# A change to a kernel

A Trainium2 kernel in raw Bass. Each change is traced through the code before it is run; then its result is given, and at the end why.

## The inputs

From the reference program:

~~~python
kernel_name = 'mk_xattn_ffn_d2_seqx_r8_496b78'
~~~

The reference program's inputs, by name, type and shape:

~~~text
x: float32 [64, 64, 256]
ctx_2048: float32 [64, 64, 256]
mask_BxS2_ik0: int32 [64, 64]
L0_xattn_W_q: float32 [64, 512]
L0_xattn_W_kv: float32 [64, 1024]
L0_xattn_W_out: float32 [512, 64]
L0_xattn_b_out: float32 [64]
L0_ffn_gate_w: float32 [16, 256]
L0_ffn_w1: float32 [16, 64, 256]
L0_ffn_w2: float32 [16, 256, 64]
L0_ffn_w3: float32 [16, 64, 256]
L0_ffn_ws_gate: float32 [256, 256]
L0_ffn_ws_up: float32 [256, 256]
L0_ffn_ws_down: float32 [256, 256]
L0_ffn_shared_gate_w: float32 [1, 256]
L1_xattn_Wq: float32 [256, 256]
L1_xattn_bq: float32 [256]
L1_xattn_Wk: float32 [256, 256]
L1_xattn_bk: float32 [256]
L1_xattn_Wv: float32 [256, 256]
L1_xattn_bv: float32 [256]
L1_xattn_Wo: float32 [256, 256]
L1_xattn_bo: float32 [256]
L1_xattn_ln_gamma: float32 [256]
L1_xattn_ln_beta: float32 [256]
L1_xattn_residual_scale: float32 []
L1_ffn_gate_w: float32 [32, 256]
L1_ffn_gate_b: float32 [32]
L1_ffn_w_gate: float32 [32, 256, 128]
L1_ffn_b_gate: float32 [32, 128]
L1_ffn_w_up: float32 [32, 256, 128]
L1_ffn_b_up: float32 [32, 128]
L1_ffn_w_down: float32 [32, 128, 256]
L1_ffn_b_down: float32 [32, 256]
~~~

## The kernel

This version passes the check below. Parts that the changes do not touch are left out, as marked.

~~~python
import concourse.bass as bass
from concourse import mybir
from contextlib import ExitStack
F32 = mybir.dt.float32
BF16 = mybir.dt.bfloat16
I32 = mybir.dt.int32
ALU = mybir.AluOpType
ACT = mybir.ActivationFunctionType
AX = mybir.AxisListType
P = 128
B, S, H = 64, 64, 256
T = B * S
NT = T // P
KT = H // P
EPS = 1e-5
A_HEADS = 8
A_DH = 64
A_N = H
LEAD = 2
class Phase:
    def __init__(self, ctx, nc, name):
        self.ctx, self.nc, self.name = ctx, nc, name
# ... lines 23 to 28 left out
    def sbuf(self, name, shape, dt=F32):
        return self.ctx.enter_context(self.nc.sbuf_tensor(f"{self.name}_{name}", shape, dt))
    def psum(self, name, shape, dt=F32):
        return self.ctx.enter_context(self.nc.psum_tensor(f"{self.name}_{name}", shape, dt))
    def sem(self, name):
        semaphore = self.nc.alloc_semaphore(f"{self.name}_{name}")
        self.semaphores.append(semaphore)
        return semaphore
def setup_attention_weights(nc, ins, sb):
    with ExitStack() as ctx:
        ph = Phase(ctx, nc, "fold")
# ... lines 40 to 43 left out
        ps = ph.psum("ps_fold", [P, 2, A_HEADS * S])
# ... lines 45 to 47 left out
        copied = ph.sem("copied")
        block = ctx.enter_context(nc.Block())
        @block.sync
        def _(sp):
            for c in range(2):
                sp.dma_start(wq[:, :, c, :], ins["wq"]).then_inc(weights_in, 16)
                sp.dma_start(wv[:, :, c, :], ins["wv"]).then_inc(weights_in, 16)
                sp.dma_start(sb["b_out"][c * S:(c + 1) * S, :], ins["b_out"]).then_inc(weights_in, 16)
            sp.dma_start(wk[:, :, :], ins["wk"]).then_inc(weights_in, 16)
            sp.dma_start(wo[:, :, :], ins["wo"]).then_inc(weights_in, 16)
        @block.gpsimd
        def _(pool):
            pool.memset(sb["minus_half"][:, :], -0.5)
            pool.memset(sb["onesf"][:, :], 1.0)
            pool.memset(sb["ident"][:, :], 0.0).then_inc(zeroed, 1)
            pool.wait_ge(zeroed, 1)
            pool.affine_select(out=sb["ident"][:, :], in_=sb["ident"][:, :], compare_op=ALU.not_equal, fill=1.0,
                               base=0, pattern=[[-1, P]], channel_multiplier=1).then_inc(zeroed, 1)
        @block.tensor
        def _(pe):
            pe.wait_ge(weights_in, 16 * 8)
            for h in range(A_HEADS):
                nc.tensor.matmul(ps[:, 0, h * S:(h + 1) * S], wq[:, h, :, :].rearrange("d c s -> d (c s)"),
                                 wk[:, h, :], start=True, stop=True)
            for h in range(A_HEADS):
                last = nc.tensor.matmul(ps[:, 1, h * S:(h + 1) * S], wv[:, h, :, :].rearrange("d c s -> d (c s)"),
                                        wo[:, h, :], start=True, stop=True)
# ... lines 75 to 95 stand in the diff
        xn = ph.sbuf("xn", [P, 2, A_N])
        stats = ph.sbuf("stats", [P, 6])
        mv = ph.sbuf("mean_var", [P, 2])
        vare = ph.sbuf("var_eps", [P, 1])
        rstd = ph.sbuf("rstd", [P, 1])
        q_sb = ph.sbuf("q_sb", [P, 2, A_N])
        prob = ph.sbuf("prob", [P, 2, 4, A_N])
        negmax = ph.sbuf("negmax", [P, 2, 4])
# ... lines 104 to 115 stand in the diff
        q_made, q_ready = ph.sem("q_made"), ph.sem("q_ready")
# ... lines 117 to 145 stand in the diff
            load(0, 1)
            for into, source in later:
# ... lines 148 to 246 stand in the diff
                step_done(act, rsum_ready, it, r - 2)
                for c in range(4):
                    last = nc.scalar.activation(prob[:, r % 2, c, :], ps_s[:, r % 2, c, :], ACT.Exp,
# ... lines 250 to 281 stand in the diff
                nc.vector.bn_aggr(mv[:, :], stats[:, :]).then_inc(ln_steps, 1)
                dve.wait_ge(ln_steps, base + 2)
# ... lines 284 to 292 stand in the diff
                step_done(dve, s_made, it, r)
                step_done(dve, exp_ready, it, r - 2)
                nc.vector.tensor_reduce(negmax[:, r % 2, :], ps_s[:, r % 2, :, :], AX.X, ALU.max,
                                        negate=True).then_inc(max_ready, 1)
            def reciprocals(it, r):
                step_done(dve, exp_ready, it, r)
                step_done(dve, prob_ready, it, r - 2)
# ... lines 300 to 342 stand in the diff
                step_done(pool, rsum_ready, it, r)
                nc.gpsimd.tensor_tensor(prob[:, r % 2, :, :], prob[:, r % 2, :, :],
                                        rsum[:, r % 2, :].unsqueeze(2).to_broadcast([P, 4, A_N]),
# ... lines 346 to 358 stand in the diff
                    step(it, r)
            for r in range(BODY):
                step(NT // 2 - 1, r)
GT = 4
NG = NT // GT
GN = GT * P
# ... lines 365 to 389 left out
def setup_constants(nc, ins, sb, moes):
    m0, m1 = moes
    TERMS = 3
    with ExitStack() as ctx:
        ph = Phase(ctx, nc, "const")
# ... lines 395 to 439 left out
        def _(sp):
            sp.dma_start(rest[:, 0, :], ins["bias_gu1"]).then_inc(bias_in, 16)
            sp.wait_ge(split, 2 * TERMS - 1)
            sp.wait_ge(zeroed, 2)
            sp.dma_start(sb["b_down"][0:m1.E, :], ins["b_down1"]).then_inc(spread, 16)
# ... lines 445 to 447 left out
def block_tables(nc, sb, m, later=(), later_loaded=None):
    E, NB = m.E, m.NB
    with ExitStack() as ctx:
        ph = Phase(ctx, nc, f"{m.name}_tables")
# ... lines 452 to 459 left out
        ps = ph.psum("ps_tables", [P, 4, 512])
# ... lines 461 to 467 left out
        def _(pe):
            nc.tensor.matmul(ps[0:E, 0, 0:1], m.total[:, :], sb["ones"][:, 0:1], start=True, stop=True)
            nc.tensor.matmul(ps[0:1, 1, 0:E], sb["ones"][:, 0:1], m.total[:, :], start=True, stop=True).then_inc(pe_done, 1)
            pe.wait_ge(dve_done, 5)
            nc.tensor.matmul(ps[0:E, 2, 0:1], sb["upto"][0:E, 0:E], blocks[:, :], start=True, stop=True)
            nc.tensor.matmul(ps[:, 2, 128:128 + E], blocks_wide[:, :], sb["before"][0:E, 0:E], start=True, stop=True)\
# ... lines 474 to 476 left out
            nc.tensor.matmul(ps[0:1, 3, 256:256 + NB], blocks[:, :], below[:, :], start=True, stop=True).then_inc(pe_done, 1)
        def pad(eng, first):
            eng.wait_ge(tables_ready, 1)
            with eng.Fori(0, E // 2) as e:
                at = eng.value_load(m.pad_row[0:1, bass.ds(e * 2 + first, 1)], min_val=0, max_val=(E - 1) * m.CAP + T)
                eng.dma_start(m.rows_in[bass.ds(at, P), :], sb["zeros"][:, :]).then_inc(padded[first], 16)
# ... lines 483 to 487 left out
        def _(dve):
            dve.wait_ge(pe_done, 1)
            nc.vector.tensor_scalar(count[:, 0:1], ps[0:E, 0, 0:1], float(P - 1), None, ALU.add).then_inc(dve_done, 1)
            nc.vector.tensor_tensor(m.pad_row[:, :], ps[0:1, 1, 0:E], m.region[0:1, 0, :], ALU.add).then_inc(tables_ready, 1)
# ... lines 492 to 499 left out
            nc.vector.tensor_copy(count[:, 1:2], ps[0:E, 2, 0:1]).then_inc(tables_ready, 1)
# ... lines 501 to 505 left out
            nc.vector.tensor_reduce(esum[:, :], wexp[:, :, :], AX.X, ALU.add).then_inc(dve_done, 1)
# ... lines 507 to 512 left out
            nc.vector.tensor_scalar(m.block_expert[:, :], ps[0:1, 3, 0:NB], float(E - 1), None, ALU.min).then_inc(dve_done, 1)
            nc.vector.tensor_scalar(row[:, 0, :], ps[0:1, 3, 0:NB], float(m.CAP), None, ALU.mult).then_inc(dve_done, 1)
            nc.vector.tensor_tensor(row[:, 1, :], sb["block_iota"][0:1, 0:NB], ps[0:1, 3, 256:256 + NB], ALU.subtract).then_inc(dve_done, 1)
            dve.wait_ge(dve_done, 12)
            nc.vector.scalar_tensor_tensor(out=m.block_row[:, :], in0=row[:, 1, :], scalar=float(P), in1=row[:, 0, :],
                                           op0=ALU.mult, op1=ALU.add).then_inc(dve_done, 1)
# ... lines 519 to 526 left out
def experts(nc, sb, m, w_gu, w_down, bias, up_ones, activate):
    NB, I = m.NB, m.I
    BODY = 4
    NI = NB // (2 * BODY)
    with ExitStack() as ctx:
        ph = Phase(ctx, nc, f"{m.name}_experts")
# ... lines 533 to 540 left out
        ps_y = ph.psum("ps_y", [P, 2, 2, H])
# ... lines 542 to 544 left out
        x_made, x_ready = ph.sem("x_made"), ph.sem("x_ready")
# ... lines 546 to 548 left out
        y_made, y_ready = ph.sem("y_made"), ph.sem("y_ready")
# ... lines 550 to 553 left out
        def done(eng, s, it, r):
            eng.wait_ge(s, it * BODY + (r + 1 + LD))
        def exists(it, r):
            return not isinstance(it, int) or 0 <= it * BODY + r < NB // 2
        def run(eng, step):
            for r in range(-2, BODY + 1):
                step(0, r)
            with eng.Fori(1, NI - 1) as it:
                for r in range(1, BODY + 1):
                    step(it, r)
            for r in range(1, BODY + 1):
                step(NI - 1, r)
        @block.sync
        def _(sp):
            top = m.E * m.CAP + (m.spare - 1) * P
            def load(it, r):
# ... lines 570 to 575 left out
                for b in range(2):
                    sp.dma_start(rows[:, r % BODY, b, :], m.rows_in[bass.ds(at[b], P), :]).then_inc(rows_loaded[r % BODY], 16)
# ... lines 578 to 583 left out
        def _(pe):
            pe.wait_ge(opened, 1)
            loaded = {}
# ... lines 587 to 592 left out
            def step(it, r):
# ... lines 594 to 623 left out
                        last = nc.tensor.transpose(ps_a[0:I, b * P:(b + 1) * P], work[:, r % 2, 3, b, :], sb["ident"][:, :])
                    last.then_inc(at_made, 1)
                if exists(it, r - 1):
# ... lines 627 to 634 left out
                    last.then_inc(y_made, 1)
            run(pe, step)
        @block.scalar
        def _(act):
            act.wait_ge(opened, 1)
            def step(it, r):
                if exists(it, r + 2):
# ... lines 642 to 644 left out
                    nc.scalar.activation(rows_t[:, q % 2, :, :, :], ps_x[:, q % 2, :, :, :], ACT.Copy).then_inc(x_ready, 1)
                if exists(it, r + 1):
                    activate.function(nc, act, done, it, r + 1, ps_gu, work, act_sems)
                if exists(it, r):
                    done(act, at_made, it, r)
                    done(act, y_made, it, r - 2)
                    nc.scalar.activation(act_t[0:I, r % 2, :, :], ps_a[0:I, 0:2 * P].rearrange("p (b t) -> p b t", b=2),
                                         ACT.Copy).then_inc(at_ready, 1)
            run(act, step)
        @block.vector
        def _(dve):
            dve.wait_ge(opened, 1)
            def step(it, r):
                def copy_out():
                    if exists(it, r - 1):
                        q = r - 1
                        done(dve, y_made, it, q)
                        if not (isinstance(it, int) and it * BODY + q < 2):
                            dve.wait_ge(rows_stored[q % 2], it * (8 * BODY) + 16 * (q // 2))
                        nc.vector.tensor_copy(outs[:, q % 2, :, :], ps_y[:, q % 2, :, :]).then_inc(y_ready, 1)
                if exists(it, r + 1):
                    activate.product(nc, dve, done, it, r + 1, ps_gu, work, act_sems, BODY, copy_out)
                else:
                    copy_out()
# ... lines 669 to 728 left out
class Routing:
    def __init__(self, ctx, nc, sb, m, wg, bias):
        ph = Phase(ctx, nc, f"{m.name}_routing")
        E, K = m.E, m.K
        self.nc, self.sb, self.m, self.wg, self.bias = nc, sb, m, wg, bias
# ... lines 734 to 744 left out
        self.ps = ph.psum("ps_logits", [P, 512])
# ... lines 746 to 755 left out
    STEPS = 9
    def step_done(self, dve, it, q, n):
        dve.wait_ge(self.steps, it * (2 * self.STEPS) + (self.STEPS * q + n))
# ... lines 759 to 765 left out
    def choose(self, dve, it, q, done):
        nc, m, K, E = self.nc, self.m, self.m.K, self.m.E
        done(dve, self.logits_made, it, q)
        ps = self.ps[:, 0:GT * self.W].rearrange("p (j e) -> p j e", j=GT)
# ... lines 770 to 802 left out
        nc, sb, m, E = self.nc, self.sb, self.m, self.m.E
# ... lines 804 to 806 left out
            nc.tensor.matmul(out, sb["before"][:, :], self.mask[:, j, :], start=True, stop=False)
# ... lines 808 to 851 left out
def shared_expert(nc, sb, m, w):
    with ExitStack() as ctx:
        ph = Phase(ctx, nc, "shared")
        x_sb = sb["x"]
# ... lines 856 to 859 left out
        xn = ph.sbuf("xn", [P, 2, GT, H])
# ... lines 861 to 866 left out
        ps_o = ph.psum("ps_o", [P, 2, H])
# ... lines 868 to 871 left out
        rstd_ready, xn_ready = ph.sem("rstd_ready"), ph.sem("xn_ready")
# ... lines 873 to 877 left out
        o_made = [ph.sem("o_made0"), ph.sem("o_made1")]
        x_ready = [ph.sem("x_ready0"), ph.sem("x_ready1")]
# ... lines 880 to 882 left out
        def exists(it, q):
            return not isinstance(it, int) or it * 2 + q < NG
# ... lines 885 to 887 left out
            def transposes(it, q):
                done(pe, xn_ready, it, q)
                done(pe, xt_ready, it, q - 1)
                for j in range(GT):
                    for kt in range(KT):
                        last = nc.tensor.transpose(ps_x[:, kt, j * P:(j + 1) * P], xn[:, q % 2, j, kt * P:(kt + 1) * P],
                                                   sb["ident"][:, :])
                last.then_inc(xt_made, 1)
# ... lines 896 to 916 left out
            def step(it, q):
                done(pe, xt_ready, it, q)
                rt.make_logits(pe, it, q, xt[:, q % 2, :, :], done)
                gate_up_half(it, q, 0)
                gate_up_half(it, q, 1)
                rt.make_ranks(pe, it, q, done)
                if exists(it, q + 1):
                    transposes(it, q + 1)
                down(it, q, 0)
                down(it, q, 1)
# ... lines 927 to 941 left out
            def step(it, q):
                done(act, rt.logits_ready, it, q)
                done(act, x_ready[1], it, q - 1)
                nc.scalar.activation(sg[:, :], rt.logits[:, :, m.E], ACT.Sigmoid).then_inc(sg_ready, 1)
                for f in range(2):
                    done(act, gu_made[f], it, q)
                    done(act, h_ready[f], it, q - 1)
                    nc.scalar.activation(silu[:, f, :], ps_gu[:, f, 0, :], ACT.Silu).then_inc(silu_ready[f], 1)
                if exists(it, q + 1):
                    copy_xt(it, q + 1)
# ... lines 952 to 1003 left out
            def step(it, q):
                if exists(it, q + 1):
                    norm_deviation(nc, pool, sb, it, q + 1, vare, rstd, norm_steps, xn_ready, rstd_ready, done)
                if exists(it, q) and not (isinstance(it, int) and it * 2 + q == 0):
                    rt.mark_sent(pool, it, q - 1)
                rt.scatter(pool, it, q, xn[:, q % 2, :, :], range(GT), done)
# ... lines 1010 to 1018 left out
def norm_statistics(nc, dve, x_sb, it, q, stats, mv, vare, norm_steps, passed):
    base = it * 6 + 3 * q
    for j in range(GT):
        last = nc.vector.bn_stats(stats[:, j, :], x_sb[:, bass.ds((it * 2 + q) * GT + j, 1), :].rearrange("p a n -> p (a n)"))
    last.then_inc(norm_steps, 1)
    dve.wait_ge(norm_steps, base + 1)
    dve.sem_inc(passed, 1)
    for j in range(GT):
        last = nc.vector.bn_aggr(mv[:, j, :], stats[:, j, :])
    last.then_inc(norm_steps, 1)
    dve.wait_ge(norm_steps, base + 2)
    nc.vector.tensor_scalar(vare[:, :], mv[:, :, 1], EPS, None, ALU.add).then_inc(norm_steps, 1)
# ... lines 1031 to 1035 left out
def norm_apply(nc, dve, x_sb, it, q, mv, rstd, xn, rstd_ready, xn_ready, done, free):
    done(dve, rstd_ready, it, q)
    free()
    for j in range(GT):
        last = nc.vector.tensor_scalar(xn[:, j, :],
                                       x_sb[:, bass.ds((it * 2 + q) * GT + j, 1), :].rearrange("p a n -> p (a n)"),
                                       mv[:, j, 0:1], rstd[:, j:j + 1], ALU.subtract, ALU.mult)
    last.then_inc(xn_ready, 1)
# ... lines 1044 to 1068 left out
def combine0(nc, sb, m):
    K = m.K
    with ExitStack() as ctx:
        ph = Phase(ctx, nc, "combine0")
# ... lines 1073 to 1095 left out
        def _(dve):
# ... lines 1097 to 1103 left out
            def tile(it, q, j):
# ... lines 1105 to 1110 left out
                for k in range(K):
                    into = x if k == K - 1 else acc[:, j, k % 2, :]
                    add = x if k == 0 else acc[:, j, (k - 1) % 2, :]
# ... lines 1114 to 1132 left out
C_HALF = C_HEADS // KT
VW = C_DH + 1
def attention1(nc, ins, sb, m, w):
    with ExitStack() as ctx:
        ph = Phase(ctx, nc, "attn1")
        x_sb, ident = sb["x"], sb["ident"]
# ... lines 1139 to 1163 left out
        ps_s = ph.psum("ps_s", [P, KT, 512])
# ... lines 1165 to 1169 left out
        loaded = [ph.sem("ct_loaded0"), ph.sem("ct_loaded1")]
# ... lines 1171 to 1185 left out
        BODY = 2 * GT
# ... lines 1187 to 1203 left out
        def run(eng, step):
            for r in range(BODY):
                step(0, r)
            with eng.Fori(1, NG // 2 - 1) as it:
                for r in range(BODY):
                    step(it, r)
            for r in range(BODY + 2 * GT + 2):
                step(NG // 2 - 1, r)
# ... lines 1212 to 1230 left out
        def _(pe):
# ... lines 1232 to 1234 left out
            def values(it, r, u):
                ct_loaded(it, r // GT)
                use_done(pe, bank_free, it, u - 1)
                for kt in range(KT):
                    last = nc.tensor.matmul(ps_q[:, 0:H], ct[:, (r // GT) % 2, kt, (r % GT) * P:(r % GT + 1) * P],
                                            w["v"][:, kt, :], start=(kt == 0), stop=(kt == KT - 1))
                last.then_inc(bank_made, 1)
            def project(it, q, f, u, weights, source):
                use_done(pe, bank_free, it, u - 1)
                for kt in range(KT):
                    last = nc.tensor.matmul(ps_q[:, :], weights[:, kt, f * P:(f + 1) * P], source[:, kt, :],
                                            start=(kt == 0), stop=(kt == KT - 1))
                last.then_inc(bank_made, 1)
# ... lines 1248 to 1265 left out
            def transposes(it, q, source, ready, free, made):
                gdone(pe, ready, it, q)
                for s, d in free:
                    gdone(pe, s, it, q + d)
                for j in range(GT):
                    for kt in range(KT):
                        last = nc.tensor.transpose(ps_x[:, kt, j * P:(j + 1) * P], source[:, j, kt * P:(kt + 1) * P], ident[:, :])
                last.then_inc(made, 1)
# ... lines 1274 to 1280 left out
            def outputs(it, r):
                tdone(pe, exp_ready, it, r)
                use_done(pe, bank_free, it, value_use(r - 2))
                tdone(pe, heads_ready, it, r - 1)
                for h in range(C_HALF):
                    for f in range(KT):
                        hh = f * C_HALF + h
                        last = nc.tensor.matmul(ps_pv[f * S:(f + 1) * S, h * 2 * VW:(h + 1) * 2 * VW],
                                                probs[:, r % 2, f, h * S:(h + 1) * S],
                                                v_bd[:, r % 4, hh, :, :].rearrange("p b d -> p (b d)"), start=True, stop=True)
                last.then_inc(pv_made, 1)
# ... lines 1292 to 1335 left out
        def _(act):
# ... lines 1337 to 1350 left out
            def copy_transposed(it, q, out, made, ready, reader):
                gdone(act, made, it, q)
                reader(it, q)
                last = nc.scalar.activation(out[:, :, :], ps_x[:, :, :], ACT.Copy)
                last.then_inc(ready, 1)
# ... lines 1356 to 1389 left out
        def _(dve):
# ... lines 1391 to 1401 left out
            def copy_values(it, r, u):
                use_done(dve, bank_made, it, u)
                tdone(dve, pv_made, it, r - 4)
                for b in range(2):
                    half = slice(b * S, (b + 1) * S)
                    last = nc.vector.tensor_tensor(v_bd[half, r % 4, :, b, 0:C_DH],
                                                   ps_q[half, 0:H].rearrange("p (h d) -> p h d", h=C_HEADS),
                                                   w["bv"][half, :].rearrange("p (h d) -> p h d", h=C_HEADS), ALU.add)
                last.then_inc(bank_free, 1)
# ... lines 1411 to 1420 left out
            def normalise(it, r):
                tdone(dve, pv_made, it, r)
                ps = ps_pv[:, 0:C_HALF * 2 * VW].rearrange("p (h b v) -> p h b v", h=C_HALF, b=2)
# ... lines 1424 to 1430 left out
            def delta_statistics(it, r):
# ... lines 1432 to 1442 left out
                nc.vector.tensor_scalar(vare_d[:, r % 2:r % 2 + 1], mv_d[:, r % 2, 1:2], w["rs"][:, 1:2], EPS,
                                        ALU.mult, ALU.add).then_inc(steps_d, 1)
            def residual(it, r):
                tile = x_sb[:, bass.ds(it * BODY + r, 1), :].rearrange("p a n -> p (a n)")
                tdone(dve, rstd_d_ready, it, r)
                tdone(dve, xb_ready, it, r)
                tdone(dve, x_ready, it, r - 1)
                nc.vector.scalar_tensor_tensor(out=scaled[:, :], in0=delta[:, r % 2, :], scalar=mv_d[:, r % 2, 0:1],
                                               in1=w["gamma"][:, :], op0=ALU.subtract, op1=ALU.mult).then_inc(scaled_ready, 1)
                tdone(dve, scaled_ready, it, r)
                nc.vector.scalar_tensor_tensor(out=tile, in0=scaled[:, :], scalar=rstd_d[:, r % 2:r % 2 + 1],
                                               in1=xb[:, r % 2, :], op0=ALU.mult, op1=ALU.add).then_inc(x_ready, 1)
# ... lines 1455 to 1496 left out
        def _(pool):
# ... lines 1498 to 1511 left out
            def add_beta(it, r):
                tdone(pool, scaled_ready, it, r - 2)
                tdone(pool, x_ready, it, r - 2)
                nc.gpsimd.tensor_tensor(xb[:, r % 2, :], x_sb[:, bass.ds(it * BODY + r, 1), :].rearrange("p a n -> p (a n)"),
                                        w["beta"][:, :], ALU.add).then_inc(xb_ready, 1)
# ... lines 1517 to 1547 left out
def setup_attention1(nc, ins, sb, w):
    with ExitStack() as ctx:
        ph = Phase(ctx, nc, "setup1")
        mask_i = ph.sbuf("mask_i", [P, NT], I32)
        rs = ph.sbuf("rs_in", [P, 1])
        loaded, steps, masked = ph.sem("weights_loaded"), ph.sem("scale_steps"), ph.sem("mask_steps")
# ... lines 1554 to 1556 left out
        def _(sp):
            for n in names:
                sp.dma_start(w[n][:, :, :], ins["w_" + n]).then_inc(loaded, 16)
            for n in ("bq", "bk"):
                sp.dma_start(w[n][:, :], ins[n]).then_inc(loaded, 16)
            for n in ("bv", "bo", "beta", "gamma", "gate_b"):
                sp.dma_start(w[n][:, :], ins[n].broadcast_to([P, w[n].shape[1]])).then_inc(loaded, 16)
            sp.dma_start(rs[:, :], ins["rs"].broadcast_to([P, 1])).then_inc(loaded, 16)
            sp.dma_start(mask_i[:, :], ins["mask"]).then_inc(loaded, 16)
        @block.vector
        def _(dve):
            dve.wait_ge(loaded, 16 * 14)
# ... lines 1569 to 1593 left out
def combine1(nc, sb, m, out):
    K, E = m.K, m.E
    with ExitStack() as ctx:
        ph = Phase(ctx, nc, "combine1")
# ... lines 1598 to 1604 left out
        ps_t = ph.psum("ps_t", [P, GT, P])
# ... lines 1606 to 1635 left out
                        last = nc.tensor.transpose(ps_t[0:E, j, :], by_expert[:, j, :], sb["ident"][:, :])
# ... lines 1637 to 1644 left out
        def _(act):
            act.wait_ge(opened, 1)
            with act.Fori(0, NG // 2) as it:
                for q in range(2):
                    act.wait_ge(we_t_made, it * 2 + (q + 1))
                    nc.scalar.activation(by_expert_t[0:E, q, :, :], ps_t[0:E, :, :], ACT.Copy).then_inc(we_t_ready, 1)
        @block.vector
        def _(dve):
# ... lines 1653 to 1656 left out
            def stage(it, q):
# ... lines 1658 to 1669 left out
                nc.vector.tensor_reduce(by_expert[:, :, :], weighted[:, :, :].rearrange("p (j k) e -> p j e k", j=GT),
                                        AX.X, ALU.add).then_inc(weight_steps, 1)
            def tile(it, q, j):
# ... lines 1673 to 1679 left out
                nc.vector.tensor_tensor(acc[:, j, 1, :], x, ps_b[:, j, 0:H], ALU.add).then_inc(steps, 1)
# ... lines 1681 to 1699 left out
            dve.wait_ge(used, NT + GT)
        @block.sync
        def _(sp):
# ... lines 1703 to 1707 left out
            sp.wait_ge(stored, 16 * NT)
def build_program(nc, ins, out):
    with ExitStack() as ctx:
# ... lines 1711 to 1714 left out
        sb = dict(x=sbt("x_sb", [P, NT, H]), ident=sbt("ident", [P, P]), minus_half=sbt("minus_half", [P, 1]),
# ... lines 1716 to 1719 left out
                  b_out=sbt("b_out", [P, 1]))
# ... lines 1721 to 1728 left out
        with ExitStack() as layer0:
# ... lines 1730 to 1734 left out
            w_gu0 = sb0("w_gu0", [P, m0.E, KT, 2 * m0.I])
            w_down0 = sb0("w_down0", [P, m0.E, H])
            sb["w_down0"] = w_down0
            later = [(w0["gate"][:, :, :], ins["w0_gate"]), (w0["shared_in"][:, :, :, :], ins["shared_in"]),
                     (w0["shared_out"][:, :, :], ins["shared_out"]), (w_gu0[:, :, :, :], ins["w_gu0"]),
                     (w_down0[0:m0.I, :, :], ins["w_down0"]), (w_down1[:, :, :], ins["w_down1"])]
# ... lines 1741 to 1748 stand in the diff
                later += [(m.rows_in[m.E * m.CAP:m.E * m.CAP + m.spare * P, :].rearrange("(c p) h -> p c h", p=P),
                           sb["zeros"][:, :].unsqueeze(1).to_broadcast([P, m.spare, H])) for m in (m0, m1)]
                attention0(nc, ins, sb, later, later_loaded)
            wait_for(nc, later_loaded, 16 * len(later))
            shared_expert(nc, sb, m0, w0)
            block_tables(nc, sb, m0)
            experts(nc, sb, m0, w_gu0, w_down0, None, None, Swish)
            combine0(nc, sb, m0)
        attention1(nc, ins, sb, m1, w1)
        with nc.sbuf_tensor("w_gu1", [P, m1.E, KT, 2 * m1.I], F32) as w_gu1:
            half = m1.E // 2
            block_tables(nc, sb, m1, [(w_gu1[:, c:c + half, :, :], ins["w_gu1"][:, c:c + half, :, :]) for c in (0, half)],
# ... lines 1761 to 1769 left out
def _heads(w):
    return w.reshape(64, 8, 64).transpose(2, 1, 0)
def _rows(w):
    return w.T.reshape(KT, P, -1).transpose(1, 0, 2)
def _layouts(a):
    import numpy as np
    w_k, w_v = np.split(a["L0_xattn_W_kv"], 2, axis=1)
    e0, e1 = a["L0_ffn_w1"].shape[0], a["L1_ffn_w_gate"].shape[0]
    gu0 = np.concatenate([a["L0_ffn_w1"], a["L0_ffn_w3"]], axis=1).transpose(0, 2, 1)
# ... lines 1779 to 1784 stand in the diff
        "shared_in": np.stack([_rows(a["L0_ffn_ws_gate"]), _rows(a["L0_ffn_ws_up"])], axis=1),
        "shared_out": _rows(a["L0_ffn_ws_down"]),
        "w_gu0": gu0.reshape(e0, KT, P, -1).transpose(2, 0, 1, 3),
        "w_down0": a["L0_ffn_w2"].transpose(2, 0, 1),
        "ctx_t": a["ctx_2048"].reshape(T, H).T.reshape(KT, P, T).transpose(1, 0, 2),
        "mask": a["mask_BxS2_ik0"].reshape(NT, P).T,
        "w_q": _rows(a["L1_xattn_Wq"]), "w_k": _rows(a["L1_xattn_Wk"]), "w_v": _rows(a["L1_xattn_Wv"]),
        "w_o": _rows(a["L1_xattn_Wo"]), "w_gate": _rows(a["L1_ffn_gate_w"]),
        "bq": a["L1_xattn_bq"].reshape(KT, P).T, "bk": a["L1_xattn_bk"].reshape(KT, P).T,
        "bv": a["L1_xattn_bv"].reshape(1, H), "bo": a["L1_xattn_bo"].reshape(1, H),
        "beta": a["L1_xattn_ln_beta"].reshape(1, H), "gamma": a["L1_xattn_ln_gamma"].reshape(1, H),
        "gate_b": a["L1_ffn_gate_b"].reshape(1, -1), "rs": a["L1_xattn_residual_scale"].reshape(1, 1),
        "w_gu1": gu1.reshape(e1, KT, P, -1).transpose(2, 0, 1, 3),
# ... lines 1798 to 1800 left out
def kernel(**inputs):
# ... lines 1802 to 1805 left out
    arrays, ins = {}, {}
    for name, a in _layouts({n: np.asarray(a) for n, a in inputs.items()}).items():
        arrays["in_" + name] = np.ascontiguousarray(a)
        ins[name] = nc.dram_tensor("in_" + name, a.shape, mybir.dt.from_np(a.dtype), kind="ExternalInput").ap()
# ... lines 1810 to 1813 left out
~~~

## The check

Each version is built for the chip and then run in the instruction-level simulator with its race detector on. The run must end, and the outputs must be finite and agree with the reference within bounds. A version can fail by a data race, a semaphore race, a deadlock, NaN or inf, wrong values, a read of memory that it has not written, or a refusal by the build. The simulator fills memory that was never written with NaN and refuses most reads of bytes that still belong to an earlier tile.

## Change 1, to the kernel above

~~~diff
--- before.py
+++ after.py
@@ -75,21 +75,22 @@
             last.then_inc(folded, 1)
         @block.vector
         def _(dve):
-            nc.vector.memset(sb["a_bd"][:, :, :], 0.0).then_inc(copied, 1)
-            nc.vector.memset(sb["ctx_bd"][:, :, :], 0.0).then_inc(copied, 1)
+            nc.vector.memset(sb["a_bd"][:, :, :, :], 0.0).then_inc(copied, 1)
+            nc.vector.memset(sb["ctx_bd"][:, :, :, :], 0.0).then_inc(copied, 1)
             dve.wait_ge(folded, 1)
             dve.wait_ge(copied, 2)
             for c in range(2):
                 half = slice(c * S, (c + 1) * S)
-                nc.vector.tensor_scalar(sb["a_bd"][half, :, half], ps[half, 0, :].rearrange("p (h s) -> p h s", h=A_HEADS),
+                nc.vector.tensor_scalar(sb["a_bd"][half, c, :, :].rearrange("p g n -> p (g n)"), ps[half, 0, :],
                                         float(A_DH) ** -0.5, None, ALU.mult).then_inc(copied, 1)
-            nc.vector.tensor_copy(sb["bv"][:, :], ps[:, 1, :]).then_inc(copied, 1)
-            dve.wait_ge(copied, 5)
+                nc.vector.tensor_copy(sb["bv"][half, :, :],
+                                      ps[half, 1, :].rearrange("p (g c s) -> p g c s", c=2, s=S)[:, :, c, :]).then_inc(copied, 1)
+            dve.wait_ge(copied, 6)
             dve.wait_ge(weights_in, 16 * 8)
 def attention0(nc, ins, sb, later=(), later_written=None):
-    HD = A_HEADS
-    STEPS = NT * HD
-    BODY = 2 * HD
+    STEPS = 8
+    TOTAL = NT * STEPS
+    BODY = 2 * STEPS
     with ExitStack() as ctx:
         ph = Phase(ctx, nc, "attn0")
         x_sb, a_bd, bv, ctx_bd, ident = sb["x"], sb["a_bd"], sb["bv"], sb["ctx_bd"], sb["ident"]
@@ -104,12 +105,13 @@
         sums = ph.sbuf("sums", [P, 2, 4])
         rsum = ph.sbuf("rsum", [P, 2, 4])
         prob_t = ph.sbuf("prob_t", [P, 2, 2, 2, A_N])
-        v_sb = ph.sbuf("v_sb", [P, 2, 2, 2, A_HEADS * S])
+        ctx_keys = ph.sbuf("ctx_keys", [P, 2, 2, 2, S])
+        y_sb = ph.sbuf("y_sb", [P, 4, A_N])
         ps_s = ph.psum("ps_s", [P, 2, 4, A_N])
         ps_t = ph.psum("ps_t", [P, 2, 2, A_N])
-        ps_qv = ph.psum("ps_qv", [P, 2, A_N])
-        ps_o = ph.psum("ps_o", [P, 512])
-        loaded = [ph.sem("pair_loaded0"), ph.sem("pair_loaded1")]
+        ps_qo = ph.psum("ps_qo", [P, 2, A_N])
+        ps_y = ph.psum("ps_y", [P, 512])
+        loaded = [ph.sem("tile_loaded0"), ph.sem("tile_loaded1")]
         ln_steps = ph.sem("ln_steps")
         rstd_ready = ph.sem("rstd_ready")
         xn_ready = ph.sem("xn_ready")
@@ -117,29 +119,41 @@
         s_made, max_ready, exp_ready = ph.sem("s_made"), ph.sem("max_ready"), ph.sem("exp_ready")
         rsum_ready, prob_ready = ph.sem("rsum_ready"), ph.sem("prob_ready")
         t_made, t_ready = ph.sem("t_made"), ph.sem("t_ready")
-        o_made = ph.sem("o_made")
-        v_made, v_ready = ph.sem("v_made"), ph.sem("v_ready")
-        x_ready = ph.sem("x_ready")
+        y_made, y_ready = ph.sem("y_made"), ph.sem("y_ready")
+        o_made, x_ready = ph.sem("o_made"), ph.sem("x_ready")
         opened = ph.sem("opened")
         passed = ph.sem("passed")
         block = ctx.enter_context(nc.Block())
         def step_done(eng, s, it, r):
             eng.wait_ge(s, it * BODY + (r + 1 + LEAD))
-        def pair_done(eng, s, it, q):
+        def two_done(eng, s, it, p):
+            eng.wait_ge(s, it * (BODY // 2) + (p + 1 + LEAD))
+        def tile_done(eng, s, it, q):
             eng.wait_ge(s, it * 2 + (q + 1 + LEAD))
-        def pair_loaded(eng, it, q):
-            eng.wait_ge(loaded[q % 2], it * 48 + 48 * (q // 2 + 1))
+        def tile_loaded(eng, it, q):
+            eng.wait_ge(loaded[q % 2], it * 64 + 64 * (q // 2 + 1))
         def exists(it, r):
-            return not isinstance(it, int) or it * BODY + r < STEPS
+            return not isinstance(it, int) or 0 <= it * BODY + r < TOTAL
+        def run(eng, step):
+            for r in range(2):
+                step(0, r)
+            with eng.Fori(0, NT // 2 - 1) as it:
+                for r in range(2, BODY + 2):
+                    step(it, r)
+            for r in range(2, BODY + 2):
+                step(NT // 2 - 1, r)
         @block.sync
         def _(sp):
             sp.wait_ge(opened, 1)
             def load(it, q):
                 tile = it * 2 + q
                 for c in range(2):
-                    sp.dma_start(ctx_bd[c * S:(c + 1) * S, q % 2, c * A_N:(c + 1) * A_N],
-                                 ins["ctx"][bass.ds(tile * 2 + c, 1), :, :].rearrange("b s n -> (b s) n"))\
+                    sp.dma_start(ctx_bd[c * S:(c + 1) * S, q % 2, :, c * A_N:(c + 1) * A_N],
+                                 ins["ctx"][bass.ds(tile * 2, 2), :, :].rearrange("b s n -> s b n"))\
                       .then_inc(loaded[q % 2], 16)
+                sp.dma_start(ctx_keys[:, q % 2, :, :, :],
+                             ins["ctx_keys"][bass.ds(tile, 1), :, :, :, :].rearrange("a p b k s -> (a p) b k s"))\
+                  .then_inc(loaded[q % 2], 16)
                 sp.dma_start(x_sb[:, bass.ds(tile, 1), :].rearrange("p a n -> p (a n)"),
                              ins["x"][bass.ds(tile * P, P), :]).then_inc(loaded[q % 2], 16)
             load(0, 0)
@@ -148,99 +162,85 @@
                 sp.dma_start(into, source).then_inc(later_written, 16)
             with sp.Fori(0, NT // 2 - 1) as it:
                 for q in range(2):
-                    step_done(sp, s_made, it, q * HD + HD - 1)
+                    step_done(sp, s_made, it, q * STEPS + STEPS - 1)
                     sp.sem_inc(passed, 1)
-                    step_done(sp, v_made, it, q * HD + HD - 1)
+                    step_done(sp, y_made, it, q * STEPS + STEPS - 1)
                     sp.sem_inc(passed, 1)
-                    pair_done(sp, xn_ready, it, q)
+                    tile_done(sp, xn_ready, it, q)
                     sp.sem_inc(passed, 1)
                     load(it, q + 2)
         @block.tensor
         def _(pe):
             pe.wait_ge(opened, 1)
             def queries(it, r):
-                pair_done(pe, xn_ready, it, r // HD)
+                tile_done(pe, xn_ready, it, r // STEPS)
                 step_done(pe, q_ready, it, r - 1)
-                if exists(it, r + 3):
-                    step_done(pe, v_ready, it, max(r + 3, HD - 2) if isinstance(it, int) and it == 0 else r + 3)
-                nc.tensor.matmul(ps_qv[:, 0, :], a_bd[:, r % HD, :], xn[:, (r // HD) % 2, :],
+                if exists(it, r - 5):
+                    two_done(pe, x_ready, it, (r - 6) // 2)
+                nc.tensor.matmul(ps_qo[:, 0, :], a_bd[:, r % 2, r % STEPS // 2, :], xn[:, (r // STEPS) % 2, :],
                                  start=True, stop=True).then_inc(q_made, 1)
             def scores(it, r):
-                pair_loaded(pe, it, r // HD)
+                tile_loaded(pe, it, r // STEPS)
                 step_done(pe, q_ready, it, r)
                 step_done(pe, exp_ready, it, r - 2)
                 for qt in range(2):
-                    last = nc.tensor.matmul(ps_s[:, r % 2, 2 * qt:2 * qt + 2, :].rearrange("p b k -> p (b k)"),
-                                            q_sb[:, r % 2, qt * P:(qt + 1) * P], ctx_bd[:, (r // HD) % 2, :],
+                    last = nc.tensor.matmul(ps_s[:, r % 2, 2 * qt:2 * qt + 2, :].rearrange("p h k -> p (h k)"),
+                                            q_sb[:, r % 2, qt * P:(qt + 1) * P], ctx_bd[:, (r // STEPS) % 2, r % 2, :],
                                             start=True, stop=True)
                 last.then_inc(s_made, 1)
+            def project(it, r):
+                step_done(pe, y_ready, it, r)
+                step_done(pe, q_ready, it, r + 5) if exists(it, r + 5) else None
+                for b in range(2):
+                    last = nc.tensor.matmul(ps_qo[b * S:(b + 1) * S, 1, :], bv[:, r % STEPS // 2, :],
+                                            y_sb[:, (r - 1 + b) % 4, :], start=True, stop=True)
+                last.then_inc(o_made, 1)
             def transposes(it, r):
                 step_done(pe, prob_ready, it, r)
                 step_done(pe, t_ready, it, r - 1)
-                for b in range(2):
+                for h in range(2):
                     for kt in range(2):
                         for qt in range(2):
-                            last = nc.tensor.transpose(ps_t[:, b, kt, qt * P:(qt + 1) * P],
-                                                       prob[:, r % 2, 2 * qt + b, kt * P:(kt + 1) * P], ident[:, :])
+                            last = nc.tensor.transpose(ps_t[:, h, kt, qt * P:(qt + 1) * P],
+                                                       prob[:, r % 2, 2 * qt + h, kt * P:(kt + 1) * P], ident[:, :])
                 last.then_inc(t_made, 1)
-            def outputs(it, r):
-                h, pair = r % HD, r // HD
+            def context_sums(it, r):
                 step_done(pe, t_ready, it, r)
-                if h == 0:
-                    step_done(pe, v_ready, it, pair * HD + HD - 1)
-                    pair_done(pe, x_ready, it, pair - 1)
+                step_done(pe, y_ready, it, r - 1)
                 for kt in range(2):
-                    for b in range(2):
-                        last = nc.tensor.matmul(ps_o[b * S:(b + 1) * S, 0:A_N],
-                                                v_sb[:, pair % 2, b, kt, h * S:(h + 1) * S], prob_t[:, r % 2, b, kt, :],
-                                                start=(h == 0 and kt == 0), stop=(h == HD - 1 and kt == 1))
-                last.then_inc(o_made, 1)
-            def values(it, r):
-                pair_loaded(pe, it, r // HD)
-                step_done(pe, v_ready, it, r - 1)
-                if not (isinstance(it, int) and it * BODY + r < HD - 1):
-                    step_done(pe, q_ready, it, r - 5)
-                b, kt, ch = (r % HD) // 4, (r % HD) // 2 % 2, r % 2
-                nc.tensor.matmul(ps_qv[:, 1, :], ctx_bd[:, (r // HD) % 2, b * A_N + kt * P:b * A_N + (kt + 1) * P],
-                                 bv[:, ch * A_N:(ch + 1) * A_N], start=True, stop=True).then_inc(v_made, 1)
+                    for h in range(2):
+                        last = nc.tensor.matmul(ps_y[h * S:(h + 1) * S, 0:A_N], ctx_keys[:, (r // STEPS) % 2, r % 2, kt, :],
+                                                prob_t[:, r % 2, h, kt, :], start=(kt == 0), stop=(kt == 1))
+                last.then_inc(y_made, 1)
             def step(it, r):
-                if exists(it, r + 7):
-                    values(it, r + 7)
                 if exists(it, r + 3):
                     queries(it, r + 3)
                 if exists(it, r + 2):
                     scores(it, r + 2)
-                transposes(it, r)
-                if r > 0 or not isinstance(it, int) or it > 0:
-                    outputs(it, r - 1)
-            for r in range(HD - 1):
-                values(0, r)
+                if r % 2 == 1 and exists(it, r - 2):
+                    project(it, r - 2)
+                if exists(it, r):
+                    transposes(it, r)
+                if exists(it, r - 1):
+                    context_sums(it, r - 1)
             queries(0, 0)
             queries(0, 1)
             scores(0, 0)
             queries(0, 2)
             scores(0, 1)
-            step(0, 0)
-            with pe.Fori(0, NT // 2 - 1) as it:
-                for r in range(1, BODY + 1):
-                    step(it, r)
-            for r in range(1, BODY):
-                step(NT // 2 - 1, r)
-            outputs(NT // 2 - 1, BODY - 1)
+            run(pe, step)
         @block.scalar
         def _(act):
             act.wait_ge(opened, 1)
-            def copy_values(it, r):
-                b, kt, ch = (r % HD) // 4, (r % HD) // 2 % 2, r % 2
-                step_done(act, v_made, it, r)
-                if r % HD == 0:
-                    step_done(act, o_made, it, (r // HD - 2) * HD + HD - 1) if not (isinstance(it, int) and it * BODY + r < BODY) else None
-                nc.scalar.activation(v_sb[:, (r // HD) % 2, b, kt, ch * A_N:(ch + 1) * A_N], ps_qv[:, 1, :],
-                                     ACT.Copy).then_inc(v_ready, 1)
             def copy_queries(it, r):
                 step_done(act, q_made, it, r)
                 step_done(act, s_made, it, r - 2)
-                nc.scalar.activation(q_sb[:, r % 2, :], ps_qv[:, 0, :], ACT.Copy).then_inc(q_ready, 1)
+                nc.scalar.activation(q_sb[:, r % 2, :], ps_qo[:, 0, :], ACT.Copy).then_inc(q_ready, 1)
+            def copy_sums(it, r):
+                step_done(act, y_made, it, r)
+                if exists(it, r - 3):
+                    two_done(act, o_made, it, (r - 4) // 2)
+                nc.scalar.activation(y_sb[:, r % 4, :], ps_y[:, 0:A_N], ACT.Copy).then_inc(y_ready, 1)
             def exps(it, r):
                 step_done(act, max_ready, it, r)
                 step_done(act, t_made, it, r - 2)
@@ -250,32 +250,25 @@
                                                 bias=negmax[:, r % 2, c:c + 1], accum_out=sums[:, r % 2, c:c + 1])
                 last.then_inc(exp_ready, 1)
             def step(it, r):
+                if exists(it, r - 2):
+                    copy_sums(it, r - 2)
                 if exists(it, r + 3):
                     copy_queries(it, r + 3)
-                if exists(it, r + 7):
-                    copy_values(it, r + 7)
                 if exists(it, r + 2):
                     exps(it, r + 2)
-            for r in range(HD - 1):
-                copy_values(0, r)
             copy_queries(0, 0)
             copy_queries(0, 1)
             exps(0, 0)
             copy_queries(0, 2)
             exps(0, 1)
-            step(0, 0)
-            with act.Fori(0, NT // 2 - 1) as it:
-                for r in range(1, BODY + 1):
-                    step(it, r)
-            for r in range(1, BODY):
-                step(NT // 2 - 1, r)
+            run(act, step)
         @block.vector
         def _(dve):
             dve.wait_ge(opened, 1)
             def norm_statistics(it, q):
                 tile = x_sb[:, bass.ds(it * 2 + q, 1), :].rearrange("p a n -> p (a n)")
                 base = it * 6 + 3 * q
-                pair_loaded(dve, it, q)
+                tile_loaded(dve, it, q)
                 nc.vector.bn_stats(stats[:, :], tile).then_inc(ln_steps, 1)
                 dve.wait_ge(ln_steps, base + 1)
                 dve.sem_inc(passed, 1)
@@ -284,9 +277,9 @@
                 nc.vector.tensor_scalar(vare[:, :], mv[:, 1:2], EPS, None, ALU.add).then_inc(ln_steps, 1)
             def norm_apply(it, q):
                 tile = x_sb[:, bass.ds(it * 2 + q, 1), :].rearrange("p a n -> p (a n)")
-                pair_done(dve, rstd_ready, it, q)
+                tile_done(dve, rstd_ready, it, q)
                 if not (isinstance(it, int) and it * 2 + q < 2):
-                    step_done(dve, q_made, it, (q - 2) * HD + HD - 1)
+                    step_done(dve, q_made, it, (q - 2) * STEPS + STEPS - 1)
                 nc.vector.tensor_scalar(xn[:, q % 2, :], tile, mv[:, 0:1], rstd[:, 0:1],
                                         ALU.subtract, ALU.mult).then_inc(xn_ready, 1)
             def maxima(it, r):
@@ -300,43 +293,41 @@
                 nc.vector.reciprocal(rsum[:, r % 2, :], sums[:, r % 2, :]).then_inc(rsum_ready, 1)
             def copy_transposed(it, r):
                 step_done(dve, t_made, it, r)
-                step_done(dve, o_made, it, r - 2)
+                step_done(dve, y_made, it, r - 2)
                 nc.vector.tensor_copy(prob_t[:, r % 2, :, :, :], ps_t[:, :, :, :]).then_inc(t_ready, 1)
-            def residual(it, q):
-                tile = x_sb[:, bass.ds(it * 2 + q, 1), :].rearrange("p a n -> p (a n)")
-                step_done(dve, o_made, it, q * HD + HD - 1)
-                nc.vector.scalar_tensor_tensor(out=tile, in0=ps_o[:, 0:A_N], scalar=sb["b_out"][:, 0:1], in1=tile,
-                                               op0=ALU.add, op1=ALU.add).then_inc(x_ready, 1)
+            def residual(it, p):
+                tile = x_sb[:, bass.ds(it * 2 + p // 4, 1), :].rearrange("p a n -> p (a n)")
+                two_done(dve, o_made, it, p)
+                two_done(dve, x_ready, it, p - 1)
+                if p % 4 == 3:
+                    nc.vector.scalar_tensor_tensor(out=tile, in0=ps_qo[:, 1, :], scalar=sb["b_out"][:, 0:1], in1=tile,
+                                                   op0=ALU.add, op1=ALU.add).then_inc(x_ready, 1)
+                else:
+                    nc.vector.tensor_tensor(tile, ps_qo[:, 1, :], tile, ALU.add).then_inc(x_ready, 1)
             def step(it, r):
-                if r % HD == 1 and not (isinstance(it, int) and it == 0 and r == 1):
-                    residual(it, r // HD - 1)
                 if exists(it, r + 2):
                     maxima(it, r + 2)
                 if exists(it, r + 1):
                     reciprocals(it, r + 1)
-                copy_transposed(it, r)
-                if r % HD == 1 and exists(it, r + HD):
-                    norm_statistics(it, r // HD + 1)
-                if r % HD == 3 and exists(it, r + HD):
-                    norm_apply(it, r // HD + 1)
+                if r % 2 == 1 and exists(it, r - 2):
+                    residual(it, (r - 3) // 2)
+                if exists(it, r):
+                    copy_transposed(it, r)
+                if r % STEPS == 1 and exists(it, r + STEPS):
+                    norm_statistics(it, r // STEPS + 1)
+                if r % STEPS == 3 and exists(it, r + STEPS):
+                    norm_apply(it, r // STEPS + 1)
             norm_statistics(0, 0)
             norm_apply(0, 0)
             maxima(0, 0)
             maxima(0, 1)
             reciprocals(0, 0)
-            step(0, 0)
-            step(0, 1)
-            with dve.Fori(0, NT // 2 - 1) as it:
-                for r in range(2, BODY + 2):
-                    step(it, r)
-            for r in range(2, BODY):
-                step(NT // 2 - 1, r)
-            residual(NT // 2 - 1, 1)
-            pair_done(dve, x_ready, NT // 2 - 1, 1)
+            run(dve, step)
+            two_done(dve, x_ready, NT // 2 - 1, BODY // 2 - 1)
         @block.gpsimd
         def _(pool):
             for s in (rstd_ready, xn_ready, q_made, q_ready, s_made, max_ready, exp_ready, rsum_ready, prob_ready,
-                      t_made, t_ready, o_made, v_made, v_ready, x_ready):
+                      t_made, t_ready, o_made, y_made, y_ready, x_ready):
                 pool.sem_inc(s, LEAD)
             pool.sem_inc(opened, 1)
             def normalise(it, r):
@@ -346,13 +337,13 @@
                                         ALU.mult).then_inc(prob_ready, 1)
             def inverse_deviation(it, q):
                 pool.wait_ge(ln_steps, it * 6 + 3 * (q + 1))
-                pair_done(pool, xn_ready, it, q - 1)
+                tile_done(pool, xn_ready, it, q - 1)
                 nc.gpsimd.tensor_tensor(rstd[:, :], vare[:, :], sb["minus_half"][:, :], ALU.pow)\
                     .then_inc(rstd_ready, 1)
             def step(it, r):
                 normalise(it, r)
-                if r % HD == 2 and exists(it, r + HD):
-                    inverse_deviation(it, r // HD + 1)
+                if r % STEPS == 2 and exists(it, r + STEPS):
+                    inverse_deviation(it, r // STEPS + 1)
             inverse_deviation(0, 0)
             with pool.Fori(0, NT // 2 - 1) as it:
                 for r in range(BODY):
@@ -1741,8 +1732,8 @@
             with ExitStack() as attention:
                 def sba(name, shape):
                     return attention.enter_context(nc.sbuf_tensor(name, shape, F32))
-                sb.update(a_bd=sba("a_bd", [P, A_HEADS, P]), bv=sba("bv", [P, A_HEADS * S]),
-                          ctx_bd=sba("ctx_bd", [P, 2, 2 * A_N]))
+                sb.update(a_bd=sba("a_bd", [P, 2, A_HEADS // 2, P]), bv=sba("bv", [P, A_HEADS // 2, S]),
+                          ctx_bd=sba("ctx_bd", [P, 2, 2, 2 * A_N]))
                 setup_attention_weights(nc, ins, sb)
                 setup_constants(nc, ins, sb, (m0, m1))
                 setup_attention1(nc, ins, sb, w1)
@@ -1779,6 +1770,7 @@
     gu1 = np.concatenate([a["L1_ffn_w_gate"], a["L1_ffn_w_up"]], axis=2)
     return {
         "x": a["x"].reshape(T, H), "ctx": a["ctx_2048"],
+        "ctx_keys": a["ctx_2048"].reshape(NT, 2, S, KT, P).transpose(0, 4, 1, 3, 2),
         "wq": _heads(a["L0_xattn_W_q"]), "wk": _heads(w_k), "wv": _heads(w_v),
         "wo": a["L0_xattn_W_out"].reshape(8, 64, 64).transpose(1, 0, 2), "b_out": a["L0_xattn_b_out"].reshape(64, 1),
         "w0_gate": _rows(np.concatenate([a["L0_ffn_gate_w"], a["L0_ffn_shared_gate_w"]])),
~~~

### Trace

1. Diff, hunk by hunk.
 - Fold setup: `a_bd` becomes [P, 2, 4, P], `ctx_bd` [P, 2, 2, 512], `bv` [P, 4, S]. `copied` now ends at 6.
 - attention0 constants: `STEPS = 8`, `TOTAL = 256`, `BODY = 16`.
 - Buffers: `v_sb` goes; `ctx_keys` and `y_sb` come. `ps_qv` becomes `ps_qo`, `ps_o` becomes `ps_y`.
 - Semaphores: `v_made` and `v_ready` go; `y_made` and `y_ready` come. `o_made` and `x_ready` now count pairs of steps through `two_done`.
 - Sync: four DMAs per tile, threshold 64, reload waits on `y_made`.
 - PE: `values` and `outputs` go; `project` and `context_sums` come, with a new wait in `queries`.
 - ACT: `copy_sums` replaces `copy_values`.
 - DVE: `residual` runs once per pair of steps.
 - Pool: new presets and renames.
 - Host: new `ctx_keys` array and new allocation shapes.

2. Fold setup. The two memsets give `copied` 2. Each c adds a `tensor_scalar` and a `tensor_copy`, so the end is 6, and `dve.wait_ge(copied, 6)` matches. `a_bd[half, c, :, :]` as "p (g n)" is 4*128 = 512 columns, equal to `ps[half, 0, :]`. Column h*64+s becomes g = h//2, n = (h%2)*64+s. The `bv` source picks head 2g+c on half c, shape [64, 4, 64] on both sides, and the two halves cover all 128 partitions. The unwritten part of `a_bd` is zeroed before the scaled writes by the wait for 2. This hunk is consistent.

3. Space. Per partition, `a_bd` stays 4096 bytes, `bv` loses 1024, `ctx_bd` gains 4096, and `v_sb` (16384) gives way to `ctx_keys` (2048) and `y_sb` (4096). During attention0 the net is 7168 bytes less; during the setup phases it is 3072 more, a small growth whose total cannot be formed from the printed lines. PSUM: `ps_s` 4 banks, `ps_t` 2, `ps_qo` 1, `ps_y` 1, which makes 8.

4. Loads. `ctx_bd[c*S:(c+1)*S, q % 2, :, c*A_N:...]` takes both batches as [64, 2, 256], matching "s b n". `ctx_keys` on the host has shape (NT, P, 2, KT, S), matching the tile slice [P, 2, 2, 64]. Four DMAs of 16 make 64 per slot, as `tile_loaded` expects. Reload waits for the tile's last `s_made`, last `y_made`, and `xn_ready`, so the readers of both context buffers are finished.

5. Mathematics. Step r is batch r % 2, head pair r % 8 // 2. `q_sb` partitions are (head in pair, channel). Scores against `ctx_bd[:, slot, r % 2, :]` give the two heads side by side. `context_sums` writes partitions h*64 of `ps_y`. Could its interleaved groups clear each other's bits? The Trainium skill's PSUM page says `first_mm` clears bank × written quadrants; h=0 writes quadrants 0-1 and h=1 writes 2-3, so neither touches the other. `project(r)` for odd r uses `y_sb` slots r-1 and r for batches 0 and 1, with `bv` of the same head pair. The values would be right if reached.

6. `copy_sums`. For slot r % 4 it waits for `o_made` of pair (r-4)//2, which read that slot last. At it = 0, r = 0 this is pair -2, threshold 1, met by the preset 2. At r = 4 it is pair 0, threshold 3, reached by `project(0, 1)`.

7. PE order, by hand. `step(it, r)` issues `queries(it, r + 3)`, `scores(it, r + 2)`, then for odd r `project(it, r - 2)`, then `transposes(it, r)` and `context_sums(it, r - 1)`. Does the new wait in `queries` ask only for projects already issued? It reads `if exists(it, r - 5): two_done(pe, x_ready, it, (r - 6) // 2)`.
 - step 2: `queries(5)` waits for pair -1, threshold 2. The preset `pool.sem_inc(s, LEAD)` gives 2; it passes.
 - step 3: `queries(6)` has (6-6)//2 = 0, threshold 0*8 + 0 + 1 + 2 = 3. `x_ready` must rise above its preset.

8. Who raises `x_ready` to 3? Only `residual(it, p)`, and p = 0 comes first, at DVE step 3 by `residual(it, (r - 3) // 2)`. It begins with `two_done(dve, o_made, it, p)`, threshold 3. `o_made` is preset to 2 and is incremented only by `last.then_inc(o_made, 1)` in `project`. The first `project` is `project(it, 1)` at PE step 3, because `exists(0, -1)` is false in `step(0, 1)`.

9. In PE step 3 that `project` stands after `queries(it, 6)`. So PE waits for `x_ready` 3, DVE waits for `o_made` 3, and the increment of `o_made` sits behind PE's own wait. `project(1)` also waits on `q_ready` of step 6, which comes from copying the result of `queries(6)`; this confirms the intended order of queries before project.

10. Could parity rescue it elsewhere? For odd arguments, `queries(9)` in step 6 waits for pair 1, whose `project(3)` was issued in step 5, which is fine. For even arguments, `queries(8)` in step 5 waits for pair 1, issued later in the same step, and `queries(10)` in step 7 does likewise for pair 2. Every even query from 6 on has the cycle, a middle trip too: at it = 7, r = 7 the wait is 56+5 = 61, whose project follows in the same step.

11. Does the first trip take this path? `run` calls steps 0 and 1, then `eng.Fori(0, NT // 2 - 1)` starts at r = 2 with it = 0. There `exists` is true for a symbolic `it`, so step 3 carries the wait at it = 0.

12. Anything earlier, in steps 0 to 2? Only `ps_qo[:, 0, :]` is in use, and each query waits for `q_ready` of the one before. `ps_y` is rewritten only after `y_ready` of the previous step. `prob_t` waits on `y_made` of r-2. No unordered access shows. The tail (it = 15, r to 17) would project pair 7 at r = 17 and is bounded by `exists`, but it is never reached.

13. Weighing: layouts, counts and space close. The one fault is the PE wait at `queries(0, 6)`, which depends on a later instruction of the same queue. It holds on every schedule, so the forecast is a hang in the first tile of attention0.

Verdict before the run: it deadlocks (chance of passing: 3 in 100).

### Result

The version deadlocked.

~~~text
DeadlockException: Deadlock detected!
simulate(): machine quiescent with 10 timeline(s) still parked — deadlock:
  Core 0: DVE waits for PE, PE waits for DVE.
  The program has branches, so an instruction said to be still to come may never run.
  Core 0: DVE is stuck at I-1881 (EventSemaphore, just before kernel.py:288): attn0_s_made (Sem108) is 7 and must be >= 8. PE I-469 (Matmult, kernel.py:187) adds 1 on each pass of its loop, and PE is stuck in that loop at I-497; 27 more instructions would add to it.
  Core 0: PE is stuck at I-497 (Matmult, kernel.py:180): attn0_x_ready (Sem118) is 2 and must be >= 3. DVE I-1894 (TensorTensor, kernel.py:306) would add 1, but comes 7 instructions after I-1881, where DVE is stuck; 15 more instructions would add to it.
  Core 0: PL is stuck at I-2364 (TensorTensor, kernel.py:335): attn0_rsum_ready (Sem111) is 6 and must be >= 7. DVE I-1872 (Reciprocal, kernel.py:293) adds 1 on each pass of its loop, and DVE is stuck in that loop at I-1881; 28 more instructions would add to it.
  Core 0: SP is stuck at I-299 (EventSemaphore): attn0_s_made (Sem108) is 7 and must be >= 10. PE I-469 (Matmult, kernel.py:187) adds 1 on each pass of its loop, and PE is stuck in that loop at I-497; 27 more instructions would add to it.
  Core 0: ACT is stuck at I-1406 (EventSemaphore, just before kernel.py:238): attn0_q_made (Sem106) is 8 and must be >= 9. PE I-458 (Matmult, kernel.py:180) adds 1 on ea
~~~

## Trying a fix

Steps 7 to 10 found this fault: PE's `attn0_x_ready` at 2, needing 3, is `queries(0, 6)`. DVE parks earlier than traced, on `attn0_s_made` 7 of 8, at `maxima(0, 5)`. The repair must make even queries wait one pair less and leave odd ones alone.

~~~diff
--- before.py
+++ after.py
@@ -177,5 +177,5 @@
                 step_done(pe, q_ready, it, r - 1)
                 if exists(it, r - 5):
-                    two_done(pe, x_ready, it, (r - 6) // 2)
+                    two_done(pe, x_ready, it, (r - 7) // 2)
                 nc.tensor.matmul(ps_qo[:, 0, :], a_bd[:, r % 2, r % STEPS // 2, :], xn[:, (r // STEPS) % 2, :],
                                  start=True, stop=True).then_inc(q_made, 1)
~~~

Query 6 now asks only for the preset 2; query 7 asks for pair 0, projected one step earlier. Every query then waits for the newest pair already projected, so the shared `ps_qo` bank stays guarded. The risk is the tail, where no queries remain: there projects 13 and 15 rely on `t_ready`, raised by DVE after the earlier residual. Wrong values hidden so far are possible, but layouts and counts agree, so a pass is likely. Chance of passing: 88 in 100.

The patched version passed the check.

The run confirms that even queries no longer wait on a project behind them, and that the tail's order and the values, reached for the first time, hold in the check; the patched version was not run on a chip. The patch cures the fault and gives up no part of the change. "Every query then waits" is too wide: queries 0 to 4 carry no `x_ready` wait, and 5 and 6 ask only for the preset.

## Why change 1 failed

The deciding rule comes from the code: a wait must not need an increment queued behind it on the same engine. Before the change, `queries(it, r + 3)` waited for `v_ready` of step r + 6, and that `values` call had been issued one step earlier. A chip would hang too: the Trainium skill's TensorE page keeps matmuls in program order, and `project(1)` itself needs `q_ready` of step 6.

The trace in hindsight. The forecast was right. Steps 7 to 9 decided it, and step 10's 56+5 = 61 recounts as 7*8+2+1+2.

Step 9 is false in "DVE waits for `o_made` 3": DVE is held before that, at `maxima(it, 5)`, because `scores(it, 5)` follows the blocked query. The `x_ready` and `o_made` circle is real, but DVE meets a nearer wait first. The root, the wait in `queries`, is the same.

The failing run gave no output to test the layout and value claims of steps 2, 4 and 5, but the patched version keeps those lines and passed, which bears them out. The setup-phase total that step 3 could not form stays unknown, beyond the fact that the kernel builds and runs to its end.

To carry over. When an engine's software-pipelined stream gains a wait, list one step's instructions in queue order and check, for every kind of index (here odd and even), that the awaited increment needs nothing queued behind the wait on the same engine, directly or through another engine. Check also which wait the partner engine meets first.
